# Batched attention, LoRA gated feed-forward, similarity stage, then 64 routed experts

A Trainium2 kernel in raw Bass, and a series of changes to it. Each change is traced through the code, then its result is given.

The kernel handles four batches of 512 tokens in a loop that runs on all engines, with an attention part, a feed-forward part in 11 chunks and a routing part, and a second block then runs the 64 experts. All SBUF buffers are placed by hand, and nearly every cross-engine and same-engine dependency inside a block is a semaphore count, pairs of matmuls on the tensor engine apart; most waits count from 1, and a `Chain` counts the steps of one engine. The front of a batch (norms, rotary queries and keys) is made on the vector engine in `XW`, `QA` and `QB`, three rows of `XN`, and the pool engine adds `QA` and `QB` into `QR`. The front of the next batch runs inside the current batch's feed-forward loop, next to `list_round`, which extracts sorted token keys into `LST` in 16-key rounds. The second block closes the list, turns it into the indices `IDX`, and gathers, computes and scatters rows for each expert.

## The inputs

The reference program's inputs, by name, type and shape:

~~~text
x: float32 [4, 512, 512]
ctx_512: float32 [4, 512, 128]
L0_xattn_q_norm_w: float32 [512]
L0_xattn_k_norm_w: float32 [128]
L0_xattn_w_out: float32 [512, 512]
L0_ffn_W_router: float32 [512, 8]
L0_ffn_W_gate: float32 [512, 1376]
L0_ffn_W_up: float32 [512, 1376]
L0_ffn_W_down: float32 [1376, 512]
L0_ffn_sA_gate: float32 [512, 8]
L0_ffn_sB_gate: float32 [8, 1376]
L0_ffn_sA_up: float32 [512, 8]
L0_ffn_sB_up: float32 [8, 1376]
L0_ffn_sA_down: float32 [1376, 8]
L0_ffn_sB_down: float32 [8, 512]
L0_ffn_A_gate: float32 [8, 512, 8]
L0_ffn_B_gate: float32 [8, 8, 1376]
L0_ffn_A_up: float32 [8, 512, 8]
L0_ffn_B_up: float32 [8, 8, 1376]
L0_ffn_A_down: float32 [8, 1376, 8]
L0_ffn_B_down: float32 [8, 8, 512]
L0_ffn_expert_bias: float32 [8]
L1_xattn_W_k: float32 [128, 128]
L1_xattn_b_k: float32 [128]
L1_xattn_ln_gamma: float32 [512]
L1_xattn_ln_beta: float32 [512]
L1_ffn_router_w: float32 [64, 512]
L1_ffn_w_gate: float32 [64, 512, 192]
L1_ffn_w_up: float32 [64, 512, 192]
L1_ffn_w_down: float32 [64, 192, 512]
~~~

## The kernel

This version passes the check below. Parts that the changes do not touch are left out, as marked.

~~~python
import concourse.bass as bass
from concourse import mybir
F32 = mybir.dt.float32
F32R = mybir.dt.float32r
BF16 = mybir.dt.bfloat16
U32 = mybir.dt.uint32
ALU = mybir.AluOpType
ACT = mybir.ActivationFunctionType
AX = mybir.AxisListType.X
P = 128
B, T, C = 4, 512, 512
NT = T // P
KC = C // P
H, G = 16, 4
HPG = H // G
HD = C // H
CKV = G * HD
ROT = HD // 2
E0, R0 = 8, 8
LR = R0 * (E0 + 1)
DFF = 1376
NF = -(-DFF // P)
PJ = E0 + 2 * LR
WBG = KC * 2 * P
WBU, WD = WBG + P, WBG + 2 * P
WAD = WD + C
WCOLS = WAD + LR
E1, K1, F1, CAP = 64, 8, 192, 128
FH = F1 // 2
NTOK = B * T
ROWS = NTOK + P
HROW = C + E1
ABSENT = -3.0e38
EPS_LN, EPS_RMS, EPS_SIM = 1e-5, 1e-5, 1e-6
# ... lines 35 to 41 left out
    def post(self, instruction):
        self.n += 1
        instruction.then_inc(self.sem, 1)
        return self.n
    def need(self, n):
        self.engine.wait_ge(self.sem, self.base + n)
    def end(self):
        assert self.n == self.per, (self.sem, self.n, self.per)
def build(nc, x, ctx_in, w, out, hx):
    place = {"at": 16896}
    def sb(name, shape, dt=F32):
        size = 1
        for s in shape[1:]:
            size *= s
        size = -(-size * mybir.dt.size(dt) // 32) * 32
        t = nc.alloc_sbuf_tensor_at(name, shape, dt, offset=place["at"])
        place["at"] += size
        assert place["at"] <= 229344, (name, place["at"])
        return t
    def sem(name):
        return nc.alloc_semaphore(name)
    PS = nc.alloc_psum_tensor("PS", [P, 8 * 512], F32)
    def bank(i, a=0, b=512, parts=P):
        return PS[0:parts, i * 512 + a:i * 512 + b]
# ... lines 66 to 73 left out
    KEYS = [sb(f"KEYS{i}", [E1, CAP + T]) for i in range(2)]
    LST = sb("LST", [E1, CAP])
    next8 = sb("next8", [E1, 8])
    mhalf = sb("mhalf", [P, 8])
    IDX = sb("IDX", [P, E1], U32)
# ... lines 79 to 97 left out
    X = sb("X", [P, NT, C])
    XIN = sb("XIN", [P, NT, C])
    CTX = sb("CTX", [P, NT, CKV])
    KVT = sb("KVT", [P, T])
    KV = sb("KV", [P, NT, CKV])
    V8 = sb("V8", [P, NT, HPG * (P + HD)])
    ST6 = sb("ST6", [P, NT, 6])
    MV = sb("MV", [P, NT, 2])
    sm = [sb(f"sm{i}", [P, NT]) for i in range(6)]
    XN = sb("XN", [P, NT, C])
    QR = sb("QR", [P, NT, C])
    KR = sb("KR", [P, NT, CKV])
    FST6 = sb("FST6", [P, 2 * NT, 6])
    FMV = sb("FMV", [P, 2 * NT, 2])
    fvar, finv = sb("fvar", [P, 2 * NT]), sb("finv", [P, 2 * NT])
    fvar2, fscale, fms = sb("fvar2", [P, NT]), sb("fscale", [P, NT]), sb("fms", [P, NT])
    XW, QA, QB = XN[:, 0, :], XN[:, 1, :], XN[:, 2, :]
    region = place["at"]
    OTH = sb("OTH", [P, KC, T], F32R)
    OTL = sb("OTL", [P, KC, T], F32R)
    Y = sb("Y", [P, NT, T])
    HN = sb("HN", [P, NT, HROW])
    KS = sb("KS", [P, NT, P])
    QS = [sb(f"QS{n}", [P, NT, P]) for n in range(HPG)]
    KST = sb("KST", [P, T], F32R)
    QST = [sb(f"QST{n}", [P, T], F32R) for n in range(HPG)]
    NM = sb("NM", [P, NT * HPG])
    NM2 = sb("NM2", [P, P])
    RM = sb("RM", [P, T], F32R)
    SUMS = sb("SUMS", [P, T])
    UN = sb("UN", [P, T])
    RD = sb("RD", [P, NT * HPG])
    RDB = sb("RDB", [P, NT * HPG, HD])
    PT = sb("PT", [P, 10, P * HPG])
    OT = sb("OT", [P, G, T])
# ... lines 133 to 137 left out
    XTH = sb("XTH", [P, KC, T], F32R)
    XTL = sb("XTL", [P, KC, T], F32R)
    WRAW = [sb(f"WRAW{s}", [P, WCOLS]) for s in range(2)]
    WHI = [sb(f"WHI{s}", [P, WCOLS], F32R) for s in range(2)]
    WLO = [sb(f"WLO{s}", [P, WCOLS], F32R) for s in range(2)]
    SIL = sb("SIL", [P, T])
    HID = sb("HID", [P, T])
    HH = [sb(f"HH{s}", [P, T], F32R) for s in range(2)]
    HL = [sb(f"HL{s}", [P, T], F32R) for s in range(2)]
    LG = sb("LG", [P, NT, 2, LR])
    LXH = sb("LXH", [LR, 2, T], F32R)
    LXL = sb("LXL", [LR, 2, T], F32R)
    LDH = sb("LDH", [LR, T], F32R)
    LDL = sb("LDL", [LR, T], F32R)
    r8 = [sb(f"r8_{i}", [P, NT, E0]) for i in range(4)]
    top2 = sb("top2", [P, NT, 8])
    WX = sb("WX", [P, NT, LR])
    WXT = sb("WXT", [LR, T])
    LD = sb("LD", [LR, T])
    place["at"] = region
    XTF = sb("XTF", [P, KC, T])
    OT1 = sb("OT1", [P, T])
    SC = sb("SC", [P, NT, E1])
    SR = sb("SR", [P, NT, E1])
    MK = sb("MK", [P, NT, E1])
# ... lines 163 to 177 left out
    ZR = sb("ZR", [P, HROW])
# ... lines 179 to 182 left out
    def span(e, n):
        return slice(e * n, (e + 1) * n) if isinstance(e, int) else bass.ds(e * n, n)
    def row(g):
        return slice(g, g + 1) if isinstance(g, int) else bass.ds(g, 1)
    def rows(ap, n):
        return ap.rearrange("(t p) c -> p t c", p=P)
    def bcast(ap, n):
        return ap.rearrange("(a n) -> a n", a=1).broadcast_to([P, n])
    names = ("x_loaded ctx_loaded rev_loaded f_in f_out f_dve alone_dve alone_pool alone_pe alone_sp "
# ... lines 192 to 199 left out
             "xn4_ready xT4_ps xT4_sb lgt_ps lgt_max lgt_exp mk_ready mk_ps key_ready "
             "hx_stored out_stored dve_step  g_dve g_pool list_dve").split()
    S = {n: sem(n) for n in names}
    w_loaded = [sem("w_loaded0"), sem("w_loaded1")]
    M = {n: sem("m_" + n) for n in ("idx xgt_ps xgt_sb gu_ps sil wc hm hmt_ps hmt_sb y_ps y_sb added".split())}
    scattered = sem("scattered")
    tables_loaded, setup_loaded, setup_dve, setup_act, tables_made = (sem(n) for n in (
        "tables_loaded", "setup_loaded", "setup_dve", "setup_act", "tables_made"))
    CONSTANTS = [(ident, w["ident"]), (identb, w["identb"]), (mask_qk, w["mask_qk"]), (mask_kq, w["mask_kq"]),
                 (dummy, w["dummy"]), (blockmask, w["blockmask"]), (sel_raw, w["sel"]), (wk, w["wk"]),
                 (rw, w["rw"]), (wo_raw, w["wo"]), (ac_raw, w["acat"]), (bd_raw, w["bdown"])]
    SETUP_LOADED = 16 * (len(CONSTANTS) + 4)
    DVE_B, DVE_G, POOL_G = KSTEPS["dve"], KSTEPS["g_dve"], KSTEPS["g_pool"]
    POOL_TABLES = 2
    def rotary_table(engine, kind, t):
        tab_c, tab_s, wt, c_, s_, nh = {"q": (cosw, sinw, wq_bc, cq, sq, H), "k": (cosk, sink, wkn_bc, ck, sk, G)}[kind]
        def heads(ap, a, b):
            return ap.rearrange("p (h d) -> p h d", h=nh)[:, :, a:b]
        def table(ap, a, b):
            return ap[:, t, a:b].unsqueeze(1).broadcast_to([P, nh, b - a])
        yield engine.tensor_tensor(heads(tab_c[:, t, :], 0, HD), heads(wt[:, :], 0, HD), table(c_, 0, HD), ALU.mult)
        yield engine.tensor_tensor(heads(tab_s[:, t, :], 0, ROT), heads(wt[:, :], ROT, HD), table(s_, 0, ROT), ALU.mult)
        yield engine.tensor_tensor(heads(tab_s[:, t, :], ROT, HD), heads(wt[:, :], 0, ROT), table(s_, ROT, HD), ALU.mult)
    def alone(engine, name):
        engine.sem_inc(S["alone_" + name], 1)
    def list_round(dve, n, c):
        step = Chain(dve, S["list_dve"], 6, n * 6)
        for h in range(2):
            src, dst = KEYS[h], KEYS[1 - h]
            alone(dve, "dve")
            step(dve.max(next8[:, :], src[:, :]))
            alone(dve, "dve")
            step(dve.match_replace(dst[:, :], next8[:, :], src[:, :], -1.0))
            step(dve.tensor_copy(LST[:, bass.ds(16 * c + 8 * h, 8)], next8[:, :]))
        step.end()
    MAX_UNITS = [(3, 0, 2, 0, 512), (3, 2, 2, 1024, 512), (2, 0, 2, 0, 512), (2, 2, 2, 1024, 512),
                 (1, 0, 4, 0, 256), (0, 0, 4, 1024, 128)]
    PROB_UNITS = [(0, n, 1) for n in range(HPG)] + [(1, n, 1) for n in range(HPG)] + [(2, 0, 2), (2, 2, 2), (3, 0, 4)]
    FIRST_STACKS = ((0, 4), (1, 6), (2, 7), (3, 4), (4, 6))
    ACT_STACKS, DVE_STACKS = 5 + 3 * (G - 1), 2 * (G - 1)
    MU, PU = len(MAX_UNITS), len(PROB_UNITS)
    with nc.Block() as block:
        @block.sync
        def _(sp):
# ... lines 244 to 249 left out
            for dst, src in ((cq, w["cos_q"]), (sq, w["sin_q"]), (ck, w["cos_k"]), (sk, w["sin_k"])):
                sp.dma_start(dst[:, :, :], src).then_inc(tables_loaded, 16)
            for dst, src, n in ((wq_bc, w["wq"], C), (wkn_bc, w["wkn"], CKV)):
                sp.dma_start(dst[:, :], bcast(src, n)).then_inc(tables_loaded, 16)
            for dst, src in CONSTANTS:
                sp.dma_start(dst[(slice(None),) * len(src.shape)], src).then_inc(setup_loaded, 16)
            sp.dma_start(bk_col[:, :], w["bk"].rearrange("(p a) -> p a", a=1)).then_inc(setup_loaded, 16)
            for dst, src, n in ((gam, w["gamma"], T), (bet, w["beta"], T), (ebias, w["ebias"], E0)):
                sp.dma_start(dst[:, :], bcast(src, n)).then_inc(setup_loaded, 16)
            sp.wait_ge(setup_dve, 1)
            sp.dma_start(hx[NTOK:ROWS, :], ZR[:, :]).then_inc(S["hx_stored"], 16)
            sp.dma_start(out[NTOK:ROWS, :], ZR[:, 0:C]).then_inc(S["out_stored"], 16)
# ... lines 262 to 288 left out
        def _(pool):
# ... lines 290 to 294 left out
            def front_power(fb, n):
                pool.wait_ge(S["f_in"], 1 + 2 * fb + n)
                if n == 1:
                    ins = pool.tensor_tensor(finv[:, :], fvar[:, :], mhalf[:, :], ALU.pow)
                else:
                    ins = pool.tensor_tensor(fms[:, :], fvar2[:, :], mhalf[:, 0:NT], ALU.pow)
                ins.then_inc(S["f_out"], 1)
            def front_q(fb, t):
                pool.wait_ge(S["qab_ready"], 1 + NT * fb + t + 1)
                if not isinstance(t, int):
                    alone(pool, "pool")
                pool.tensor_tensor(QR[:, row(t), :], QA.unsqueeze(1), QB.unsqueeze(1), ALU.add).then_inc(S["q_ready"], 1)
            gstep = Chain(pool, S["g_pool"], POOL_G)
            def stacks(gi, g):
                gstep.base, gstep.n = gi * POOL_G, 0
                pool.wait_ge(S["stack_T"], 1 + 5 * gi)
                kin = KR[:, :, cols(g, HD)].unsqueeze(2).broadcast_to([P, NT, 2, HD])
                ks = KS[:, :, :].rearrange("p t (r s d) -> p t r s d", r=2, s=2)
                alone(pool, "pool")
                gstep(pool.tensor_copy(ks[:, :, :, 0, :].bitcast(F32R), kin))
                alone(pool, "pool")
                pool.tensor_tensor(ks[:, :, :, 1, :], kin, ks[:, :, :, 0, :], ALU.subtract).then_inc(S["stack_ready"], 1)
                for n in range(HPG):
                    qin = QR[:, :, cols(g, P, n * HD, HD)].unsqueeze(2).broadcast_to([P, NT, 2, HD])
                    qs = QS[n][:, :, :].rearrange("p t (s r d) -> p t s r d", r=2, s=2)
                    gstep(pool.tensor_copy(qs[:, :, 0, :, :].bitcast(F32R), qin))
                    alone(pool, "pool")
                    pool.tensor_tensor(qs[:, :, 1, :, :], qin, qs[:, :, 0, :, :], ALU.subtract).then_inc(S["stack_ready"], 1)
                gstep.end()
            def values(gi, g):
                pool.wait_ge(S["pv_ps"], 1 + gi)
                alone(pool, "pool")
                diagonal = V8[:, :, :].rearrange("p t (n c) -> p t n c", c=P + HD)[:, :, :, 0:HD]
                pool.tensor_copy(diagonal, CTX[:, :, cols(g, HD)].unsqueeze(2).broadcast_to(
                    [P, NT, HPG, HD])).then_inc(S["v_ready"], 1)
            def first_group(fb):
                pool.wait_ge(S["q_ready"], 1 + NT * (fb + 1))
                pool.wait_ge(S["k_ready"], 1 + fb + 1)
                stacks(fb * G, 0)
                values(fb * G, 0)
            front_power(0, 1)
            front_power(0, 2)
            pool.wait_ge(tables_loaded, 16 * 6)
            for t in range(NT - POOL_TABLES, NT):
                for operation in rotary_table(pool, "q", t):
                    operation.then_inc(tables_made, 1)
            for t in range(NT):
                front_q(0, t)
            first_group(0)
            with pool.Fori(0, B) as b:
                def power(n):
                    pool.wait_ge(S["norm_in"], 1 + 4 * b + n)
                    pool.tensor_tensor(sm[1][:, :], sm[0][:, :], mhalf[:, 0:NT], ALU.pow).then_inc(S["norm_out"], 1)
                def split_output(gi, g):
                    pool.wait_ge(S["o_ready"], 1 + gi + 1)
                    alone(pool, "pool")
                    pool.tensor_copy(OTH[:, row(g), :], OT[:, row(g), :]).then_inc(S["oT_hi"], 1)
                    pool.wait_ge(S["oT_hi"], 1 + (G - 1) * b + g + 1)
                    alone(pool, "pool")
# ... lines 354 to 380 left out
                def two_chunks(i):
                    for d in (1, 2):
                        hidden(2 * i + d, d % 2)
                        hidden_tail(2 * i + d, d % 2)
                        if d == 1 and isinstance(i, int):
                            front_power(b + 1, 2)
                    front_q(b + 1, i)
# ... lines 388 to 400 left out
        def _(act):
            act.wait_ge(setup_loaded, SETUP_LOADED)
            for dst, src in ((woH, wo_raw), (acH, ac_raw), (sel, sel_raw)):
                act.activation(dst[:, :, :], src[:, :, :], ACT.Copy).then_inc(setup_act, 1)
            act.activation(bdH[:, :], bd_raw[:, :], ACT.Copy).then_inc(setup_act, 1)
            def first_group(fb):
                act.wait_ge(S["ctxT_ps"], 1 + fb + 1)
                act.activation(XN[:, 3, :], bank(5), ACT.Copy).then_inc(S["ctxT_sb"], 1)
                for item, bk in FIRST_STACKS:
                    if item == 3:
                        act.wait_ge(S["kvT_ps"], 1 + fb + 1)
                        act.activation(KVT[:, :], bank(5), ACT.Identity, bias=bk_col[:, 0:1]).then_inc(S["kv_act"], 1)
                    act.wait_ge(S["stack_T"], 1 + 5 * G * fb + item + 1)
                    act.activation(([KST] + QST)[item][:, :], bank(bk), ACT.Copy).then_inc(S["stack_sb_a"], 1)
                act.wait_ge(S["kv_ps"], 1 + fb + 1)
                act.activation(KV[:, :, :], bank(7).rearrange("p (t d) -> p t d", t=NT),
                               ACT.Copy).then_inc(S["kv_row"], 1)
            first_group(0)
            with act.Fori(0, B) as b:
                def stacks(gi):
                    for item, dst in ((0, KST), (1, QST[0]), (3, QST[2])):
                        act.wait_ge(S["stack_T"], 1 + 5 * gi + item + 1)
                        act.activation(dst[:, :], bank(item), ACT.Copy).then_inc(S["stack_sb_a"], 1)
                def probabilities(gi):
                    for u, (j, n0, nh) in enumerate(PROB_UNITS):
                        act.wait_ge(S["st_ps"], 1 + PU * gi + u + 1)
                        act.activation(PTj(j)[:, n0:n0 + nh, :], bank(4 + u % 2, 0, nh * (NT - j) * P).rearrange(
                            "p (n q) -> p n q", n=nh), ACT.Exp).then_inc(S["pt_ready"], 1)
                def unload(gi):
                    act.wait_ge(S["pv_ps"], 1 + gi + 1)
                    lo, hi = slice(0, P // 2), slice(P // 2, P)
                    act.wait_ge(S["sums_T"], 1 + gi)
                    act.activation(SUMS[lo, :], PS[hi, 6 * 512:7 * 512], ACT.Copy).then_inc(S["sums_sb"], 1)
                    act.activation(SUMS[hi, :], PS[lo, 7 * 512:8 * 512], ACT.Copy).then_inc(S["sums_sb"], 1)
                    act.wait_ge(S["o_ready"], 1 + gi)
                    act.activation(UN[lo, :], PS[lo, 6 * 512:7 * 512], ACT.Copy).then_inc(S["out_sb"], 1)
                    act.activation(UN[hi, :], PS[hi, 7 * 512:8 * 512], ACT.Copy).then_inc(S["out_sb"], 1)
                with act.Fori(0, G - 1) as g:
                    probabilities(b * G + g)
                    stacks(b * G + g + 1)
# ... lines 441 to 443 left out
                act.wait_ge(S["o_ready"], 1 + G * (b + 1))
                act.activation(OTH[:, G - 1, :], OT[:, G - 1, :], ACT.Copy).then_inc(S["oT_last_hi"], 1)
                act.wait_ge(S["op_ps"], 1 + NT * (b + 1))
                for t in range(NT):
                    act.wait_ge(S["xT_ps"], 1 + NT * b + t + 1)
                    act.activation(XTH[:, :, t * P:(t + 1) * P], bank(4 + t).rearrange("p (k q) -> p k q", k=KC),
                                   ACT.Copy).then_inc(S["xT_hi"], 1)
                N0, N1 = NF // 2 + 1, NF // 2
                def wg_hi(f, slot, loads):
                    act.wait_ge(w_loaded[slot], 16 * loads)
                    act.activation(WHI[slot][:, 0:WD], WRAW[slot][:, 0:WD], ACT.Copy).then_inc(S["wg_hi"], 1)
                wg_hi(0, 0, b * N0 + 1)
                act.wait_ge(S["pj_ps"], 1 + 2 * (b + 1))
                act.activation(r8[0][:, :, :], projected[:, :, 0:E0], ACT.Exp, scale=-1.0).then_inc(S["sig_ready"], 1)
                def wd_hi(slot):
                    act.activation(WHI[slot][:, WD:WCOLS], WRAW[slot][:, WD:WCOLS], ACT.Copy).then_inc(S["wd_hi"], 1)
                def silu(f):
                    act.wait_ge(S["gate_ps"], 1 + b * NF + f + 1)
                    act.wait_ge(S["hid_ready"], 1 + b * NF + f)
                    act.activation(SIL[:, :], bank(0), ACT.Silu).then_inc(S["sil_ready"], 1)
                def chunk(f, slot, next_loads):
                    if next_loads is not None:
                        act.wait_ge(S["up_ps"], 1 + b * NF + f)
                        wg_hi(f + 1, 1 - slot, next_loads)
                    if not (isinstance(f, int) and f < 2):
                        act.wait_ge(S["dn_ps"], 1 + b * NF + f - 1)
                    wd_hi(slot)
                    silu(f)
                for h in range(2):
                    act.wait_ge(S["lx_ps"], 1 + 2 * b + h + 1)
                    act.activation(LXH[:, h, :], bank(6 + h, parts=LR), ACT.Copy).then_inc(S["lx_hi"], 1)
                act.wait_ge(S["wxT_ps"], 1 + b + 1)
                act.activation(WXT[:, :], bank(3, parts=LR), ACT.Copy).then_inc(S["wxT_sb"], 1)
                chunk(0, 0, b * N1 + 1)
                with act.Fori(0, NF // 2 - 1) as i:
# ... lines 479 to 482 left out
                act.wait_ge(S["ld_ready"], 1 + b + 1)
                act.activation(LDH[:, :], LD[:, :], ACT.Copy).then_inc(S["ld_hi"], 1)
                for t in range(NT):
                    act.wait_ge(S["xT3_ps"], 1 + NT * b + t + 1)
                    act.activation(XTF[:, :, t * P:(t + 1) * P], bank(t).rearrange("p (k q) -> p k q", k=KC),
                                   ACT.Copy).then_inc(S["xT3_sb"], 1)
                act.wait_ge(S["o1_ps"], 1 + b + 1)
                act.activation(OT1[:, :], bank(4), ACT.Copy, scale=float(C) ** -0.5).then_inc(S["o1_sb"], 1)
# ... lines 491 to 495 left out
                for t in range(NT):
                    act.wait_ge(S["xT4_ps"], 1 + NT * b + t + 1)
                    act.activation(XTF[:, :, t * P:(t + 1) * P], bank(4 + t).rearrange("p (k q) -> p k q", k=KC),
                                   ACT.Copy).then_inc(S["xT4_sb"], 1)
                act.wait_ge(S["lgt_max"], 1 + b + 1)
                act.activation(SC[:, :, :], SC[:, :, :], ACT.Exp).then_inc(S["lgt_exp"], 1)
                act.wait_ge(S["lgt_exp"], 1 + b + 1)
        @block.vector
        def _(dve):
            step = Chain(dve, S["dve_step"], DVE_B)
            gstep = Chain(dve, S["g_dve"], DVE_G)
            fstep = Chain(dve, S["f_dve"], KSTEPS["f_dve"])
            def sig(instruction, name, value):
                instruction.then_inc(S[name], 1)
                dve.wait_ge(S[name], 1 + value)
            def front_norms(fb):
                fstep.base, fstep.n = fb * KSTEPS["f_dve"], 0
                dve.wait_ge(S["ctx_loaded"], 16 * (fb + 1))
                dve.wait_ge(S["x_loaded"], 16 * (fb + 1))
                alone(dve, "dve")
                for i in range(2 * NT):
                    ins = dve.bn_stats(FST6[:, i, :], CTX[:, i, :] if i < NT else XIN[:, i - NT, :])
                    if i < 2 * NT - 1:
                        ins.then_inc(S["f_dve"], 1)
                        fstep.n += 1
                    else:
                        fstep(ins)
                for i in range(2 * NT):
                    alone(dve, "dve")
                    ins = dve.bn_aggr(FMV[:, i, :], FST6[:, i, :])
                    if i < 2 * NT - 1:
                        ins.then_inc(S["f_dve"], 1)
                        fstep.n += 1
                    else:
                        fstep(ins)
                fstep(dve.tensor_tensor(fscale[:, :], FMV[:, 0:NT, 0], FMV[:, 0:NT, 0], ALU.mult))
                fstep(dve.tensor_tensor(fscale[:, :], fscale[:, :], FMV[:, 0:NT, 1], ALU.add))
                fstep(dve.tensor_scalar(fvar[:, 0:NT], fscale[:, :], EPS_RMS, None, ALU.add))
                sig(dve.tensor_scalar(fvar[:, NT:2 * NT], FMV[:, NT:2 * NT, 1], EPS_LN, None, ALU.add),
                    "f_in", 2 * fb + 1)
            def front_scales(fb):
                dve.wait_ge(S["f_out"], 1 + 2 * fb + 1)
                fstep(dve.tensor_tensor(fscale[:, :], finv[:, NT:2 * NT], finv[:, NT:2 * NT], ALU.mult))
                fstep(dve.tensor_tensor(fscale[:, :], fscale[:, :], FMV[:, NT:2 * NT, 1], ALU.mult))
                sig(dve.tensor_scalar(fvar2[:, :], fscale[:, :], EPS_RMS, None, ALU.add), "f_in", 2 * fb + 2)
                dve.wait_ge(S["f_out"], 1 + 2 * fb + 2)
                fstep(dve.tensor_tensor(fscale[:, :], finv[:, NT:2 * NT], fms[:, :], ALU.mult))
            def rotary(xm, qa, qb, tab_c, tab_s, last):
                hv = lambda ap, a, z: ap.rearrange("p (h d) -> p h d", d=HD)[:, :, a:z]
                fstep(dve.tensor_tensor(qa, xm, tab_c, ALU.mult))
                fstep(dve.tensor_tensor(hv(qb, 0, ROT), hv(xm, ROT, HD), hv(tab_s, 0, ROT), ALU.mult))
                last(dve.tensor_tensor(hv(qb, ROT, HD), hv(xm, 0, ROT), hv(tab_s, ROT, HD), ALU.mult))
            def front_q(fb, t):
                if isinstance(t, int):
                    xt, sc, mn, tc, ts = XIN[:, t, :], fscale[:, t:t + 1], FMV[:, NT + t, 0:1], cosw[:, t, :], sinw[:, t, :]
                else:
                    xt, sc, mn = (XIN[:, bass.ds(t, 1), :].rearrange("p t c -> p (t c)"), fscale[:, bass.ds(t, 1)],
                                  FMV[:, bass.ds(NT + t, 1), 0])
                    tc, ts = (tab[:, bass.ds(t, 1), :].rearrange("p t c -> p (t c)") for tab in (cosw, sinw))
                dve.wait_ge(S["q_ready"], 1 + NT * fb + t)
                fstep(dve.tensor_scalar(XW, xt, mn, sc, ALU.subtract, ALU.mult))
                rotary(XW, QA, QB, tc, ts, lambda ins: sig(ins, "qab_ready", NT * fb + t + 1))
            def front_k(fb):
                dve.wait_ge(S["q_ready"], 1 + NT * (fb + 1))
                flat = lambda ap: ap.rearrange("p t c -> p (t c)")
                fstep(dve.tensor_tensor(XW.rearrange("p (t c) -> p t c", t=NT), CTX[:, :, :],
                                        finv[:, 0:NT].unsqueeze(2).broadcast_to([P, NT, CKV]), ALU.mult))
                rotary(XW, QA, QB, flat(cosk[:, :, :]), flat(sink[:, :, :]), fstep)
                sig(dve.tensor_tensor(flat(KR[:, :, :]), QA, QB, ALU.add), "k_ready", fb + 1)
            setup = Chain(dve, setup_dve, None)
            setup(dve.memset(ZR[:, :], 0.0))
            setup(dve.memset(zrow[:, :], 0.0))
            setup(dve.memset(mhalf[:, :], -0.5))
            setup(dve.memset(V8[:, :, :], 0.0))
            for n in range(HPG):
                c0 = n * P + (n * HD + P // 2) % P
                setup(dve.memset(V8[:, :, c0:c0 + HD], 1.0))
            setup(dve.memset(LST[:, :], 0.0))
            setup(dve.memset(KEYS[0][:, CAP:CAP + T], 0.0))
            front_norms(0)
            front_scales(0)
            dve.wait_ge(tables_loaded, 16 * 6)
            for t in range(NT):
                for kind in ("k", "q") if t < NT - POOL_TABLES else ("k",):
                    for operation in rotary_table(dve, kind, t):
                        setup(operation)
            dve.wait_ge(tables_made, 3 * POOL_TABLES)
            for t in range(NT):
                front_q(0, t)
            front_k(0)
            fstep.end()
            dve.wait_ge(setup_loaded, SETUP_LOADED)
            dve.wait_ge(setup_act, 4)
            setup(dve.tensor_tensor(woL[:, :, :], wo_raw[:, :, :], woH[:, :, :], ALU.subtract))
            setup(dve.tensor_tensor(acL[:, :, :], ac_raw[:, :, :], acH[:, :, :], ALU.subtract))
            setup(dve.tensor_tensor(bdL[:, :], bd_raw[:, :], bdH[:, :], ALU.subtract))
            with dve.Fori(0, B) as b:
# ... lines 593 to 608 left out
                def variances(eps):
                    norms[0] += 1
                    sig(dve.tensor_scalar(sm[0][:, :], MV[:, :, 1], eps, None, ALU.add), "norm_in", 4 * b + norms[0])
                def layer_norm(make, name, dst, ready):
                    stats(lambda t: X[:, t, :], make, name)
                    variances(EPS_LN)
# ... lines 615 to 633 left out
                                          bank(3, 0, P).unsqueeze(1).broadcast_to([P, NT, P]), blockmask[:, :, :],
                                          ALU.mult), "rm_ready", gi + 1)
                def normalise(gi, g):
                    dve.wait_ge(S["sums_T"], 1 + gi + 1)
                    dve.wait_ge(S["inv_ps"], 1 + gi)
                    ones = bank(0).rearrange("p (t n d) -> p t n d", t=NT, n=HPG)
                    gstep(dve.reciprocal(RD[:, :].rearrange("p (t n) -> p t n", t=NT), ones[:, :, :, 0]))
                    sig(dve.tensor_copy(RDB[:, :, :], RD[:, :].unsqueeze(2).broadcast_to([P, NT * HPG, HD])),
                        "sums_inv", gi + 1)
                    dve.wait_ge(S["oT_lo"], 1 + (G - 1) * b)
                    dve.wait_ge(S["oT_last_lo"], 1 + b)
                    dve.wait_ge(S["inv_ps"], 1 + gi + 1)
                    dve.wait_ge(S["out_sb"], 1 + 2 * (gi + 1))
# ... lines 647 to 667 left out
                def x1(t):
                    dve.wait_ge(S["op_ps"], 1 + NT * b + t + 1)
                    dve.tensor_tensor(X[:, t, :], bank(2 + t), XIN[:, t, :], ALU.add).then_inc(S["x1_ready"], 1)
                layer_norm(x1, "x1_ready", XN, "xn_ready")
                for t in range(NT):
                    dve.wait_ge(S["xT_hi"], 1 + NT * b + t + 1)
                    sl = slice(t * P, (t + 1) * P)
                    sig(dve.tensor_tensor(XTL[:, :, sl], bank(4 + t).rearrange("p (k q) -> p k q", k=KC),
                                          XTH[:, :, sl], ALU.subtract), "xT_lo", NT * b + t + 1)
                def w_rest(n, slot, a, z, hi, lo):
                    dve.wait_ge(S[hi], 1 + b * NF + n + 1)
                    sig(dve.tensor_tensor(WLO[slot][:, a:z], WRAW[slot][:, a:z], WHI[slot][:, a:z], ALU.subtract),
                        lo, b * NF + n + 1)
# ... lines 681 to 705 left out
                sig(dve.tensor_tensor(LG[:, :, :, :], projected[:, :, E0:PJ].rearrange("p t (h r) -> p t h r", h=2),
                                      WX[:, :, :].unsqueeze(2).broadcast_to([P, NT, 2, LR]), ALU.mult),
                    "lg_ready", b + 1)
                def chunk(f, slot, last=False, meanwhile=lambda: None):
                    if not last:
                        w_rest(f + 1, 1 - slot, 0, WD, "wg_hi", "wg_lo")
                    w_rest(f, slot, WD, WCOLS, "wd_hi", "wd_lo")
                    meanwhile()
                    dve.wait_ge(S["sil_ready"], 1 + b * NF + f + 1)
                    dve.wait_ge(S["up_ps"], 1 + b * NF + f + 1)
                    dve.wait_ge(S["hl_ready"], 1 + b * NF + f)
                    sig(dve.tensor_tensor(HID[:, :], SIL[:, :], bank(1), ALU.mult), "hid_ready", b * NF + f + 1)
# ... lines 718 to 725 left out
                def two_chunks(i):
                    for d in (1, 2):
                        chunk(2 * i + d, d % 2)
                        if d == 1 and isinstance(i, int):
                            front_scales(b + 1)
                        list_round(dve, (NF // 2 - 1) * 2 * b + 2 * i + d - 1, 2 * i + d - 1)
                        if d == 2:
                            fstep.base, fstep.n = (b + 1) * KSTEPS["f_dve"] + fdone + i * 3, 0
                            front_q(b + 1, i)
                two_chunks(0)
                alone(dve, "dve")
                with dve.Fori(1, NF // 2 - 1) as i:
                    two_chunks(i)
                chunk(NF - 2, 1)
                fstep.base, fstep.n = (b + 1) * KSTEPS["f_dve"], fdone + 3 * NT
                front_k(b + 1)
                fstep.end()
                chunk(NF - 1, 0, last=True)
                dve.wait_ge(S["ha_ps"], 1 + b + 1)
                dve.wait_ge(S["wxT_sb"], 1 + b + 1)
                sig(dve.tensor_tensor(LD[:, :], bank(2, parts=LR), WXT[:, :], ALU.mult), "ld_ready", b + 1)
                dve.wait_ge(S["ld_hi"], 1 + b + 1)
                sig(dve.tensor_tensor(LDL[:, :], LD[:, :], LDH[:, :], ALU.subtract), "ld_lo", b + 1)
                def x2(t):
                    dve.wait_ge(S["ffn_ps"], 1 + NT * b + t + 1)
                    dve.tensor_tensor(X[:, t, :], bank(4 + t), X[:, t, :], ALU.add).then_inc(S["x2_ready"], 1)
                layer_norm(x2, "x2_ready", XN, "xn3_ready")
                stats(bank, lambda t: None, "sim_ps")
# ... lines 754 to 772 left out
                def x3(t):
                    dve.scalar_tensor_tensor(out=X[:, t, :], in0=Y[:, t, :], scalar=sm[2][:, t:t + 1],
                                             in1=X[:, t, :], op0=ALU.mult, op1=ALU.add).then_inc(S["x3_ready"], 1)
                dve.wait_ge(S["hx_stored"], 16 * (b + 1))
                layer_norm(x3, "x3_ready", HN, "xn4_ready")
# ... lines 778 to 836 left out
            def first_group(fb, o1_read):
                pe.wait_ge(S["ctx_loaded"], 16 * (fb + 1))
                for t in range(NT):
                    mm = pe.transpose(bank(5, t * P, (t + 1) * P), CTX[:, t, :], ident[:, :])
                mm.then_inc(S["ctxT_ps"], 1)
                if o1_read is not None:
                    pe.wait_ge(S["o1_sb"], o1_read)
                stack_T(fb * G, FIRST_STACKS[0:3])
                pe.wait_ge(S["ctxT_sb"], 1 + fb + 1)
                ctxT = XN[:, 3, :]
                pe.matmul(bank(5), wk[:, :], ctxT, start=True, stop=True).then_inc(S["kvT_ps"], 1)
                for i in (3, 4):
                    pe.wait_ge(S["stack_sb_a"], 1 + ACT_STACKS * fb + i - 2)
                    stack_T(fb * G, FIRST_STACKS[i:i + 1])
                pe.wait_ge(S["stack_sb_a"], 1 + ACT_STACKS * fb + 3)
                pe.wait_ge(S["kv_act"], 1 + fb + 1)
                for t in range(NT):
                    mm = pe.transpose(bank(7, t * P, (t + 1) * P), KVT[:, t * P:(t + 1) * P], ident[:, :])
                mm.then_inc(S["kv_ps"], 1)
# ... lines 856 to 1088 left out
    LT = sb("LT", [P, E1])
    lv = sb("lv", [P, E1])
    NW = NX = 12
# ... lines 1092 to 1094 left out
    XG = [sb(f"XG{s}", [P, HROW]) for s in range(NX)]
    XGT = [sb(f"XGT{s}", [P, KC, P]) for s in range(2)]
    WC = [sb(f"WC{s}", [P, 1]) for s in range(2)]
    SL = [sb(f"SL{s}", [P, F1]) for s in range(2)]
    HM = [sb(f"HM{s}", [P, F1]) for s in range(2)]
    HMT = [sb(f"HMT{s}", [FH, 2, P]) for s in range(2)]
    YE = [sb(f"YE{s}", [P, C]) for s in range(4)]
# ... lines 1102 to 1104 left out
    AHEAD = 4
# ... lines 1106 to 1114 left out
    with nc.Block() as block:
        @block.sync
        def _(sp):
            def load(e, s):
                sp.dma_start(W1[s][:, :, :], w["w1"][span(e, P), :].rearrange(
                    "p (k f) -> p k f", k=KC)).then_inc(expert_loaded[s], 16)
                sp.dma_start(W2[s][:, :, :], w["w2"][span(e, FH), :].rearrange(
                    "p (h c) -> p h c", h=2)).then_inc(expert_loaded[s], 16)
            for s in range(NW):
                load(s, s)
            def reload(e, s, r):
                sp.wait_ge(M["y_ps"], 1 + e + 1 - NW)
                alone(sp, "sp")
                sp.wait_ge(expert_loaded[s], 32 * r)
                alone(sp, "sp")
                load(e, s)
            experts(sp, reload, NW, E1)
        @block.gpsimd
        def _(pool):
            def gather(e, s):
                alone(pool, "pool")
                pool.tensor_copy(IDX1[s][:, :], IDX[:, bass.ds(e, 1)]).then_inc(M["idx"], 1)
                pool.wait_ge(M["idx"], 1 + e + 1)
                alone(pool, "pool")
                pool.indirect_dma_start(out=XG[s][:, :], out_offset=None, in_=hx,
                                        in_offset=bass.IndirectOffsetOnAxis(ap=IDX1[s][:, 0:1], axis=0),
                                        ).then_inc(gathered[s], 16)
            def scatter(e, s, first=False):
                if not first:
                    pool.wait_ge(scattered, 16 * e)
                    alone(pool, "pool")
                pool.sem_inc(M["added"], 1)
                pool.wait_ge(M["y_sb"], 1 + e + 1)
                alone(pool, "pool")
                pool.indirect_dma_start(out=out, out_offset=bass.IndirectOffsetOnAxis(ap=IDX1[s][:, 0:1], axis=0),
                                        in_=YE[s % 4][:, :], in_offset=None, compute_op=ALU.add,
                                        ).then_inc(scattered, 16)
            def expert(e, s, r):
                scatter(e, s)
                pool.wait_ge(M["hm"], 1 + e + AHEAD - NX + 1)
                gather(e + AHEAD, (s + AHEAD) % NX)
            pool.wait_ge(idx_ready, 1)
            for e in range(AHEAD):
                gather(e, e)
            for e in range(NX - AHEAD):
                scatter(e, e, first=(e == 0))
                gather(e + AHEAD, e + AHEAD)
            alone(pool, "pool")
            experts(pool, expert, NX - AHEAD, E1 - AHEAD)
            for e in range(E1 - AHEAD, E1):
                scatter(e, e % NX)
            pool.wait_ge(scattered, 16 * E1)
        @block.tensor
        def _(pe):
# ... lines 1169 to 1184 left out
            def hidden_T(e, s):
                pe.wait_ge(M["hm"], 1 + e + 1)
                pe.wait_ge(M["hmt_sb"], 1 + e)
                for h in range(2):
                    mm = pe.transpose(bank(4 + s % 2, h * P, (h + 1) * P, parts=FH), HM[s % 2][:, h * FH:(h + 1) * FH],
                                      ident[:, :])
                mm.then_inc(M["hmt_ps"], 1)
# ... lines 1192 to 1197 left out
            pe.wait_ge(lst_ready, 2)
            pe.transpose(bank(0, 0, E1), LST[:, :], ident[0:E1, 0:E1]).then_inc(lst_ps, 1)
            pe.wait_ge(idx_ready, 1)
            rows_T(0, 0, 0)
# ... lines 1202 to 1213 left out
        def _(act):
            def rows_T(e, u):
                act.wait_ge(M["xgt_ps"], 1 + e + 1)
                act.wait_ge(M["gu_ps"], 1 + e - 1 if not isinstance(e, int) or e > 1 else 1)
                act.activation(XGT[u][:, :, :], bank(u).rearrange("p (k q) -> p k q", k=KC),
                               ACT.Copy).then_inc(M["xgt_sb"], 1)
            def silu(e, u):
                act.wait_ge(M["gu_ps"], 1 + e + 1)
                act.wait_ge(M["hm"], 1 + e - 1 if not isinstance(e, int) or e > 1 else 1)
                act.activation(SL[u][:, :], bank(2 + u, 0, F1), ACT.Silu).then_inc(M["sil"], 1)
            def down(e, s):
                act.wait_ge(M["y_ps"], 1 + e + 1)
                if not isinstance(e, int) or e > 3:
                    act.wait_ge(M["added"], 1 + e - 3)
                act.activation(YE[s % 4][:, :], bank(6 + s % 2), ACT.Copy).then_inc(M["y_sb"], 1)
            rows_T(0, 0)
            silu(0, 0)
            rows_T(1, 1)
            def expert(e, s, r):
                silu(e, s % 2)
                if not (isinstance(e, int) and e == E1 - 1):
                    rows_T(e + 1, (s + 1) % 2)
                down(e - 1, (s - 1) % NW)
            for e in range(1, 5):
                expert(e, e, 0)
            experts(act, expert, 5, E1)
            down(E1 - 1, (E1 - 1) % NW)
        @block.vector
        def _(dve):
            dve.tensor_copy(KEYS[0][:, 0:CAP], LST[:, :]).then_inc(lst_ready, 1)
            dve.wait_ge(lst_ready, 1)
            done = 6 * B * (NF // 2 - 1) * 2
            step = Chain(dve, S["list_dve"], 2 * CAP // 8, done)
            for c in range(CAP // 8):
                src, dst, group = KEYS[c % 2], KEYS[1 - c % 2], LST[:, 8 * c:8 * c + 8]
                step(dve.max(group, src[:, :]))
                step(dve.match_replace(dst[:, :], group, src[:, :], -1.0))
            step.end()
            dve.memset(lv[:, :], 0.0).then_inc(lst_ready, 1)
            dve.wait_ge(lst_ps, 1)
            dve.wait_ge(lst_ready, 2)
            step = Chain(dve, S["list_dve"], 4, done + 2 * CAP // 8)
            lt = bank(0, 0, E1)
            step(dve.tensor_scalar(lv[:, :], lt, 0.0, None, ALU.is_gt))
            step(dve.tensor_scalar(LT[:, :], lt, -1.0, float(2 * NTOK), ALU.mult, ALU.add))
            step(dve.tensor_scalar(LT[:, :], LT[:, :], dummy[:, 0:1], None, ALU.subtract))
            step(dve.tensor_tensor(LT[:, :], LT[:, :], lv[:, :], ALU.mult))
            dve.tensor_scalar(IDX[:, :], LT[:, :], dummy[:, 0:1], None, ALU.add).then_inc(idx_ready, 1)
            def gated(e, s, r):
                u = s % 2
                dve.wait_ge(M["hm"], 1 + e - 1 if not isinstance(e, int) or e > 1 else 1)
                dve.tensor_copy(WC[u][:, :], XG[s][:, bass.ds(C + e, 1)]).then_inc(M["wc"], 1)
                dve.wait_ge(M["wc"], 1 + e + 1)
                dve.wait_ge(M["sil"], 1 + e + 1)
                dve.scalar_tensor_tensor(out=HM[u][:, :], in0=SL[u][:, :], scalar=WC[u][:, 0:1],
                                         in1=bank(2 + u, F1, 2 * F1), op0=ALU.mult,
                                         op1=ALU.mult).then_inc(M["hm"], 1)
            def hidden_T(e, u):
                dve.wait_ge(M["hmt_ps"], 1 + e + 1)
                dve.wait_ge(M["y_ps"], 1 + e - 1 if not isinstance(e, int) or e > 1 else 1)
                dve.tensor_copy(HMT[u][:, :, :], bank(4 + u, 0, 2 * P, parts=FH).rearrange(
                    "p (h q) -> p h q", h=2)).then_inc(M["hmt_sb"], 1)
            dve.wait_ge(gathered[0], 16)
            gated(0, 0, 0)
            def expert(e, s, r):
                hidden_T(e - 1, (s - 1) % 2)
                dve.wait_ge(gathered[s], 16 * (r + 1))
                gated(e, s, r)
            experts(dve, expert, 1, E1)
            hidden_T(E1 - 1, 1)
BY_DMA = {"x_loaded", "ctx_loaded", "hx_stored", "out_stored", "dve_step", "g_dve", "g_pool", "list_dve", "f_dve", "rev_loaded"}
KSTEPS = {"f_dve": 38, "dve": 80, "g_dve": 2, "g_pool": 5}
def shape_constants():
    import numpy as np
    p = np.arange(P)
    c = {}
    c["ident"] = np.eye(P, dtype=np.float32)
    bf = mybir.dt.np(BF16)
# ... lines 1292 to 1296 left out
    c["revt"] = np.tile(2 * NTOK - np.arange(NTOK, dtype=np.float32), (E1, 1))
# ... lines 1298 to 1348 left out
def kernel(**inputs):
# ... lines 1350 to 1354 left out
    ap = {k[3:]: nc.dram_tensor(k, v.shape, mybir.dt.from_np(v.dtype), kind="ExternalInput").ap()
          for k, v in arrays.items()}
    out = nc.dram_tensor("out", (ROWS, C), F32, kind="ExternalOutput").ap()
    hx = nc.dram_tensor("hx", (ROWS, HROW), F32, kind="Internal").ap()
# ... lines 1359 to 1362 left out
~~~

## The check

Each version is built for the chip and then run in the instruction-level simulator with its race detector on. The run must end, and the outputs must be finite and agree with the reference within bounds. A version can fail by a data race (a PSUM bank conflict among them), a semaphore race, a deadlock, NaN or inf, wrong values, a read of memory that it has not written, or a refusal by the build. The simulator fills memory that was never written with NaN and refuses most reads of bytes that still belong to an earlier tile.

## Change 1, to the kernel above

~~~diff
--- before.py
+++ after.py
@@ -112,6 +112,7 @@
     fvar, finv = sb("fvar", [P, 2 * NT]), sb("finv", [P, 2 * NT])
     fvar2, fscale, fms = sb("fvar2", [P, NT]), sb("fscale", [P, NT]), sb("fms", [P, NT])
     XW, QA, QB = XN[:, 0, :], XN[:, 1, :], XN[:, 2, :]
+    FIRST_QAB = ((QA, QB), (XN[:, 3, :], X[:, 0, :]))
     region = place["at"]
     OTH = sb("OTH", [P, KC, T], F32R)
     OTL = sb("OTL", [P, KC, T], F32R)
@@ -299,11 +300,11 @@
                 else:
                     ins = pool.tensor_tensor(fms[:, :], fvar2[:, :], mhalf[:, 0:NT], ALU.pow)
                 ins.then_inc(S["f_out"], 1)
-            def front_q(fb, t):
+            def front_q(fb, t, qab=(QA, QB)):
                 pool.wait_ge(S["qab_ready"], 1 + NT * fb + t + 1)
                 if not isinstance(t, int):
                     alone(pool, "pool")
-                pool.tensor_tensor(QR[:, row(t), :], QA.unsqueeze(1), QB.unsqueeze(1), ALU.add).then_inc(S["q_ready"], 1)
+                pool.tensor_tensor(QR[:, row(t), :], qab[0].unsqueeze(1), qab[1].unsqueeze(1), ALU.add).then_inc(S["q_ready"], 1)
             gstep = Chain(pool, S["g_pool"], POOL_G)
             def stacks(gi, g):
                 gstep.base, gstep.n = gi * POOL_G, 0
@@ -339,7 +340,7 @@
                 for operation in rotary_table(pool, "q", t):
                     operation.then_inc(tables_made, 1)
             for t in range(NT):
-                front_q(0, t)
+                front_q(0, t, FIRST_QAB[t % len(FIRST_QAB)])
             first_group(0)
             with pool.Fori(0, B) as b:
                 def power(n):
@@ -545,18 +546,16 @@
                 fstep(dve.tensor_tensor(qa, xm, tab_c, ALU.mult))
                 fstep(dve.tensor_tensor(hv(qb, 0, ROT), hv(xm, ROT, HD), hv(tab_s, 0, ROT), ALU.mult))
                 last(dve.tensor_tensor(hv(qb, ROT, HD), hv(xm, 0, ROT), hv(tab_s, ROT, HD), ALU.mult))
-            def front_q(fb, t):
+            def front_q(fb, t, qab=(QA, QB)):
                 if isinstance(t, int):
                     xt, sc, mn, tc, ts = XIN[:, t, :], fscale[:, t:t + 1], FMV[:, NT + t, 0:1], cosw[:, t, :], sinw[:, t, :]
                 else:
                     xt, sc, mn = (XIN[:, bass.ds(t, 1), :].rearrange("p t c -> p (t c)"), fscale[:, bass.ds(t, 1)],
                                   FMV[:, bass.ds(NT + t, 1), 0])
                     tc, ts = (tab[:, bass.ds(t, 1), :].rearrange("p t c -> p (t c)") for tab in (cosw, sinw))
-                dve.wait_ge(S["q_ready"], 1 + NT * fb + t)
                 fstep(dve.tensor_scalar(XW, xt, mn, sc, ALU.subtract, ALU.mult))
-                rotary(XW, QA, QB, tc, ts, lambda ins: sig(ins, "qab_ready", NT * fb + t + 1))
+                rotary(XW, *qab, tc, ts, lambda ins: sig(ins, "qab_ready", NT * fb + t + 1))
             def front_k(fb):
-                dve.wait_ge(S["q_ready"], 1 + NT * (fb + 1))
                 flat = lambda ap: ap.rearrange("p t c -> p (t c)")
                 fstep(dve.tensor_tensor(XW.rearrange("p (t c) -> p t c", t=NT), CTX[:, :, :],
                                         finv[:, 0:NT].unsqueeze(2).broadcast_to([P, NT, CKV]), ALU.mult))
@@ -566,22 +565,26 @@
             setup(dve.memset(ZR[:, :], 0.0))
             setup(dve.memset(zrow[:, :], 0.0))
             setup(dve.memset(mhalf[:, :], -0.5))
+            front_norms(0)
             setup(dve.memset(V8[:, :, :], 0.0))
+            front_scales(0)
+            setup.post(dve.memset(LST[:, :], 0.0))
+            setup.post(dve.memset(KEYS[0][:, CAP:CAP + T], 0.0))
             for n in range(HPG):
                 c0 = n * P + (n * HD + P // 2) % P
-                setup(dve.memset(V8[:, :, c0:c0 + HD], 1.0))
-            setup(dve.memset(LST[:, :], 0.0))
-            setup(dve.memset(KEYS[0][:, CAP:CAP + T], 0.0))
-            front_norms(0)
-            front_scales(0)
+                setup.post(dve.memset(V8[:, :, c0:c0 + HD], 1.0))
             dve.wait_ge(tables_loaded, 16 * 6)
             for t in range(NT):
                 for kind in ("k", "q") if t < NT - POOL_TABLES else ("k",):
                     for operation in rotary_table(dve, kind, t):
-                        setup(operation)
+                        setup.post(operation)
+            setup.need(setup.n)
             dve.wait_ge(tables_made, 3 * POOL_TABLES)
             for t in range(NT):
-                front_q(0, t)
+                if t >= len(FIRST_QAB):
+                    dve.wait_ge(S["q_ready"], 1 + t - len(FIRST_QAB) + 1)
+                front_q(0, t, FIRST_QAB[t % len(FIRST_QAB)])
+            dve.wait_ge(S["q_ready"], 1 + NT - 1)
             front_k(0)
             fstep.end()
             dve.wait_ge(setup_loaded, SETUP_LOADED)
@@ -731,6 +734,7 @@
                         list_round(dve, (NF // 2 - 1) * 2 * b + 2 * i + d - 1, 2 * i + d - 1)
                         if d == 2:
                             fstep.base, fstep.n = (b + 1) * KSTEPS["f_dve"] + fdone + i * 3, 0
+                            dve.wait_ge(S["q_ready"], 1 + NT * (b + 1) + i)
                             front_q(b + 1, i)
                 two_chunks(0)
                 alone(dve, "dve")
@@ -738,6 +742,7 @@
                     two_chunks(i)
                 chunk(NF - 2, 1)
                 fstep.base, fstep.n = (b + 1) * KSTEPS["f_dve"], fdone + 3 * NT
+                dve.wait_ge(S["q_ready"], 1 + NT * (b + 2))
                 front_k(b + 1)
                 fstep.end()
                 chunk(NF - 1, 0, last=True)
~~~

The change alternates the first batch's `front_q` between two buffer pairs, the second being `XN[:, 3, :]` and `X[:, 0, :]`, moves the `q_ready` waits to the callers, and reorders setup with fewer waits. Two things are to be checked: whether each `q_ready` wait covers the last read of the pair overwritten next, and whether no other engine touches `XN[:, 3, :]` while `front_q` uses it.

`FIRST_QAB` gives t = 0 and 2 the pair `QA, QB`, and t = 1 and 3 the second pair. `q_ready` counts from 1. Before t = 2 the vector engine waits for 2, the pool's add of t = 0; before t = 3 for 3, the add of t = 1; before `front_k(0)` for 4, the add of t = 2, which is the last reader of `QA` and `QB` there. These reuses are ordered.

`XN[:, 3, :]` has a user already: the scalar engine's `first_group(0)` runs `act.activation(XN[:, 3, :], bank(5), ACT.Copy)` once `ctxT_ps` is posted, and the tensor engine reads the row as `ctxT`. The vector engine reaches its t = 1 product into `qa` through DMA counts, its own counts, and the pool's `f_out` and `tables_made`. In the printed lines the pool waits only for `f_in` and `tables_loaded` before those posts. None of these counts follows the scalar engine's copy, so two engines write one row with no order between them, and the matmul with `wk` can read rotary products in place of the context.

Verdict: it fails with a data race.

Result: the version failed with a data race.

~~~text
RaceCondition: Single-core race (core 0)
WRITE(XN_94) without proper synchronization with prior op WRITE(XN_94) which is Activation instruction #5, but this WRITE is only synchronized with Activation instructions through #0.
Prior Instruction I-830 : ACT Activation wait:S[ctxT_ps]>=2 out=[dt.float32@XN_94_set+1536:[[2048, 128], [1, 512]]] in=[dt.float32@PS_set+2560:[[4096, 128], [1, 512]], 0, 1, 0] func=ActivationFunctionType.Copy  update:S[ctxT_sb]++1
Current Instruction I-1294 : DVE TensorTensor wait:S[f_dve]>=26 out=[dt.float32@XN_94_set+1536:[[2048, 128], [1, 512]]] in=[dt.float32@XN_94_set:[[2048, 128], [1, 512]], dt.float32@cosw_64_set+512:[[2048, 128], [1, 512]]] op=AluOpType.mult  update:S[f_dve]++1
~~~

## Change 2, to the kernel above

~~~diff
--- before.py
+++ after.py
@@ -112,6 +112,7 @@
     fvar, finv = sb("fvar", [P, 2 * NT]), sb("finv", [P, 2 * NT])
     fvar2, fscale, fms = sb("fvar2", [P, NT]), sb("fscale", [P, NT]), sb("fms", [P, NT])
     XW, QA, QB = XN[:, 0, :], XN[:, 1, :], XN[:, 2, :]
+    FIRST_QAB = ((QA, QB), (X[:, 0, :], X[:, 1, :]))
     region = place["at"]
     OTH = sb("OTH", [P, KC, T], F32R)
     OTL = sb("OTL", [P, KC, T], F32R)
@@ -299,11 +300,11 @@
                 else:
                     ins = pool.tensor_tensor(fms[:, :], fvar2[:, :], mhalf[:, 0:NT], ALU.pow)
                 ins.then_inc(S["f_out"], 1)
-            def front_q(fb, t):
+            def front_q(fb, t, qab=(QA, QB)):
                 pool.wait_ge(S["qab_ready"], 1 + NT * fb + t + 1)
                 if not isinstance(t, int):
                     alone(pool, "pool")
-                pool.tensor_tensor(QR[:, row(t), :], QA.unsqueeze(1), QB.unsqueeze(1), ALU.add).then_inc(S["q_ready"], 1)
+                pool.tensor_tensor(QR[:, row(t), :], qab[0].unsqueeze(1), qab[1].unsqueeze(1), ALU.add).then_inc(S["q_ready"], 1)
             gstep = Chain(pool, S["g_pool"], POOL_G)
             def stacks(gi, g):
                 gstep.base, gstep.n = gi * POOL_G, 0
@@ -339,7 +340,7 @@
                 for operation in rotary_table(pool, "q", t):
                     operation.then_inc(tables_made, 1)
             for t in range(NT):
-                front_q(0, t)
+                front_q(0, t, FIRST_QAB[t % len(FIRST_QAB)])
             first_group(0)
             with pool.Fori(0, B) as b:
                 def power(n):
@@ -545,18 +546,16 @@
                 fstep(dve.tensor_tensor(qa, xm, tab_c, ALU.mult))
                 fstep(dve.tensor_tensor(hv(qb, 0, ROT), hv(xm, ROT, HD), hv(tab_s, 0, ROT), ALU.mult))
                 last(dve.tensor_tensor(hv(qb, ROT, HD), hv(xm, 0, ROT), hv(tab_s, ROT, HD), ALU.mult))
-            def front_q(fb, t):
+            def front_q(fb, t, qab=(QA, QB)):
                 if isinstance(t, int):
                     xt, sc, mn, tc, ts = XIN[:, t, :], fscale[:, t:t + 1], FMV[:, NT + t, 0:1], cosw[:, t, :], sinw[:, t, :]
                 else:
                     xt, sc, mn = (XIN[:, bass.ds(t, 1), :].rearrange("p t c -> p (t c)"), fscale[:, bass.ds(t, 1)],
                                   FMV[:, bass.ds(NT + t, 1), 0])
                     tc, ts = (tab[:, bass.ds(t, 1), :].rearrange("p t c -> p (t c)") for tab in (cosw, sinw))
-                dve.wait_ge(S["q_ready"], 1 + NT * fb + t)
                 fstep(dve.tensor_scalar(XW, xt, mn, sc, ALU.subtract, ALU.mult))
-                rotary(XW, QA, QB, tc, ts, lambda ins: sig(ins, "qab_ready", NT * fb + t + 1))
+                rotary(XW, *qab, tc, ts, lambda ins: sig(ins, "qab_ready", NT * fb + t + 1))
             def front_k(fb):
-                dve.wait_ge(S["q_ready"], 1 + NT * (fb + 1))
                 flat = lambda ap: ap.rearrange("p t c -> p (t c)")
                 fstep(dve.tensor_tensor(XW.rearrange("p (t c) -> p t c", t=NT), CTX[:, :, :],
                                         finv[:, 0:NT].unsqueeze(2).broadcast_to([P, NT, CKV]), ALU.mult))
@@ -566,22 +565,26 @@
             setup(dve.memset(ZR[:, :], 0.0))
             setup(dve.memset(zrow[:, :], 0.0))
             setup(dve.memset(mhalf[:, :], -0.5))
+            front_norms(0)
             setup(dve.memset(V8[:, :, :], 0.0))
+            front_scales(0)
+            setup.post(dve.memset(LST[:, :], 0.0))
+            setup.post(dve.memset(KEYS[0][:, CAP:CAP + T], 0.0))
             for n in range(HPG):
                 c0 = n * P + (n * HD + P // 2) % P
-                setup(dve.memset(V8[:, :, c0:c0 + HD], 1.0))
-            setup(dve.memset(LST[:, :], 0.0))
-            setup(dve.memset(KEYS[0][:, CAP:CAP + T], 0.0))
-            front_norms(0)
-            front_scales(0)
+                setup.post(dve.memset(V8[:, :, c0:c0 + HD], 1.0))
             dve.wait_ge(tables_loaded, 16 * 6)
             for t in range(NT):
                 for kind in ("k", "q") if t < NT - POOL_TABLES else ("k",):
                     for operation in rotary_table(dve, kind, t):
-                        setup(operation)
+                        setup.post(operation)
+            setup.need(setup.n)
             dve.wait_ge(tables_made, 3 * POOL_TABLES)
             for t in range(NT):
-                front_q(0, t)
+                if t >= len(FIRST_QAB):
+                    dve.wait_ge(S["q_ready"], 1 + t - len(FIRST_QAB) + 1)
+                front_q(0, t, FIRST_QAB[t % len(FIRST_QAB)])
+            dve.wait_ge(S["q_ready"], 1 + NT - 1)
             front_k(0)
             fstep.end()
             dve.wait_ge(setup_loaded, SETUP_LOADED)
@@ -731,6 +734,7 @@
                         list_round(dve, (NF // 2 - 1) * 2 * b + 2 * i + d - 1, 2 * i + d - 1)
                         if d == 2:
                             fstep.base, fstep.n = (b + 1) * KSTEPS["f_dve"] + fdone + i * 3, 0
+                            dve.wait_ge(S["q_ready"], 1 + NT * (b + 1) + i)
                             front_q(b + 1, i)
                 two_chunks(0)
                 alone(dve, "dve")
@@ -738,6 +742,7 @@
                     two_chunks(i)
                 chunk(NF - 2, 1)
                 fstep.base, fstep.n = (b + 1) * KSTEPS["f_dve"], fdone + 3 * NT
+                dve.wait_ge(S["q_ready"], 1 + NT * (b + 2))
                 front_k(b + 1)
                 fstep.end()
                 chunk(NF - 1, 0, last=True)
~~~

The change alternates the first batch's `front_q` between `QA`, `QB` and the first two rows of `X`, moves the `q_ready` waits to the callers, and reorders setup with fewer waits. Two things are to be checked: whether `X[:, 0, :]` and `X[:, 1, :]` have no other user until the pool's last read, and whether each `q_ready` wait protects the pair overwritten next.

`X` is allocated before `region`, so the later layouts that restart at `region` do not overlap it. The input lands in `XIN`, which is a separate tile. In the first batch `x1(t)` writes `X[:, t, :]` whole, from `bank(2 + t)` and `XIN`, after waiting on `op_ps`. That projection needs the attention of batch 0, whose stacks the pool builds only after `pool.wait_ge(S["q_ready"], 1 + NT * (fb + 1))`, a count of 5 that includes all four adds. The pool has therefore finished with rows 0 and 1 when `x1` overwrites them.

`q_ready` counts from 1. Before t = 2 the wait is 2, the add of t = 0 from `QA, QB`; before t = 3 it is 3, the add of t = 1 from `X`. Before `front_k(0)` it is 4, the add of t = 2. In the loop, `1 + NT * (b + 1) + i` and `1 + NT * (b + 2)` equal the removed waits at `fb` = b + 1.

The posted memsets and table operations write disjoint ranges, and `setup.need(setup.n)` waits for all of them before the first `front_q`.

Verdict: it passes the check.

Result: the version passed the check.

## Change 3, on top of change 2

~~~diff
--- before.py
+++ after.py
@@ -742,7 +742,6 @@
                     two_chunks(i)
                 chunk(NF - 2, 1)
                 fstep.base, fstep.n = (b + 1) * KSTEPS["f_dve"], fdone + 3 * NT
-                dve.wait_ge(S["q_ready"], 1 + NT * (b + 2))
                 front_k(b + 1)
                 fstep.end()
                 chunk(NF - 1, 0, last=True)
@@ -1247,13 +1246,11 @@
         def _(dve):
             dve.tensor_copy(KEYS[0][:, 0:CAP], LST[:, :]).then_inc(lst_ready, 1)
             dve.wait_ge(lst_ready, 1)
-            done = 6 * B * (NF // 2 - 1) * 2
-            step = Chain(dve, S["list_dve"], 2 * CAP // 8, done)
-            for c in range(CAP // 8):
-                src, dst, group = KEYS[c % 2], KEYS[1 - c % 2], LST[:, 8 * c:8 * c + 8]
-                step(dve.max(group, src[:, :]))
-                step(dve.match_replace(dst[:, :], group, src[:, :], -1.0))
-            step.end()
+            done = B * (NF // 2 - 1) * 2
+            alone(dve, "dve")
+            with dve.Fori(0, CAP // 16) as i:
+                list_round(dve, done + i, i)
+            dve.wait_ge(S["list_dve"], 6 * (done + CAP // 16))
             dve.memset(lv[:, :], 0.0).then_inc(lst_ready, 1)
             dve.wait_ge(lst_ps, 1)
             dve.wait_ge(lst_ready, 2)
~~~

The change removes the `q_ready` wait before `front_k(b + 1)` and replaces the unrolled closing list loop by a `Fori` over `list_round`. Two things are to be checked: whether the pool's last read of `QA` and `QB` is ordered before `front_k` overwrites them, and whether the base of the `Chain` that builds `LT` equals the count `list_dve` has reached.

`front_q(b + 1, i)` runs for i = 0 to 3. Before i = 3 the vector engine waits for `1 + NT * (b + 1) + 3`, which covers the pool's adds of rows 0 to 2. It then refills `QA` and `QB`, and `qab_ready` releases the add of row 3. Next comes `chunk(NF - 2, 1)` with f = 9. Its `hl_ready` wait covers chunks 0 to 8, and the pool's `two_chunks(3)` issues `hidden(8, 0)` and `hidden_tail(8, 0)` before that add. `front_k(b + 1)` then writes `XW`, and after it `QA` from `XW` and `cosk`. The fourth `q_ready` increment is awaited nowhere on this path, so already at b = 0 `QA` is overwritten while the pool may still be reading it.

`done` is now 32 rounds, and `list_dve` reaches 6 * (32 + 8) = 240, but the `LT` chain starts at `done + 2 * CAP // 8` = 64. Its waits pass at once, which is a second fault. It lies in the second block, after all batches, so the write of `QA` is met first.

Verdict: it fails with a data race.

Result: the version failed with a data race.

~~~text
RaceCondition: Single-core race (core 0)
WRITE(XN_94) without proper synchronization with prior op READ(XN_94) which is Pool instruction #92, but this WRITE is only synchronized with Pool instructions through #91.
Prior Instruction I-731 :  PL TensorTensor out=[dt.float32@QR_95_set:R[Pool_tmp_736][[2048, 128], [1, 512]]] in=[dt.float32@XN_94_set+512:[[2048, 128], [1, 512]], dt.float32@XN_94_set+1024:[[2048, 128], [1, 512]]] op=AluOpType.add  update:S[q_ready]++1
Current Instruction I-2111 : DVE TensorTensor wait:S[f_dve]>=R[DVE_tmp_2108] out=[dt.float32@XN_94_set+512:[[2048, 128], [1, 512]]] in=[dt.float32@XN_94_set:[[2048, 128], [1, 512]], dt.float32@cosk_66_set:[[512, 128], [1, 512]]] op=AluOpType.mult  update:S[f_dve]++1
~~~

## Change 4, on top of change 2

~~~diff
--- before.py
+++ after.py
@@ -565,22 +565,24 @@
             setup(dve.memset(ZR[:, :], 0.0))
             setup(dve.memset(zrow[:, :], 0.0))
             setup(dve.memset(mhalf[:, :], -0.5))
-            front_norms(0)
-            setup(dve.memset(V8[:, :, :], 0.0))
-            front_scales(0)
             setup.post(dve.memset(LST[:, :], 0.0))
             setup.post(dve.memset(KEYS[0][:, CAP:CAP + T], 0.0))
+            setup(dve.memset(V8[:, :, :], 0.0))
             for n in range(HPG):
                 c0 = n * P + (n * HD + P // 2) % P
                 setup.post(dve.memset(V8[:, :, c0:c0 + HD], 1.0))
+            front_norms(0)
             dve.wait_ge(tables_loaded, 16 * 6)
             for t in range(NT):
                 for kind in ("k", "q") if t < NT - POOL_TABLES else ("k",):
                     for operation in rotary_table(dve, kind, t):
                         setup.post(operation)
+                if t == 0:
+                    front_scales(0)
             setup.need(setup.n)
-            dve.wait_ge(tables_made, 3 * POOL_TABLES)
             for t in range(NT):
+                if t == NT - POOL_TABLES:
+                    dve.wait_ge(tables_made, 3 * POOL_TABLES)
                 if t >= len(FIRST_QAB):
                     dve.wait_ge(S["q_ready"], 1 + t - len(FIRST_QAB) + 1)
                 front_q(0, t, FIRST_QAB[t % len(FIRST_QAB)])
~~~

The change puts the setup memsets before `front_norms(0)`, runs `front_scales(0)` after the first row of rotary tables, and delays the `tables_made` wait to the third `front_q`. Two things are to be checked: whether the first two `front_q` calls read only rows of `cosw` and `sinw` that the vector engine made, and whether `front_scales(0)` and the pool's `front_power` can always release each other.

`front_q(0, t)` reads `cosw[:, t, :]` and `sinw[:, t, :]`. With `NT` = 4 and `POOL_TABLES` = 2, the vector engine makes `"q"` rows 0 and 1 and the pool rows 2 and 3. The setup count is 10 after the memsets (3 + 2 + 1 + 4) and 28 after 12 `"k"` and 6 `"q"` operations, and `setup.need(setup.n)` waits for all 28 before t = 0. At t = 2 the wait on `tables_made` for 6 covers the pool's six posts. Each row is complete before it is read.

`front_norms(0)` ends by raising `f_in` to 2. `front_power(0, 1)` waits for that, with `mhalf` set earlier, and raises `f_out` to 2, which `front_scales(0)` awaits. The latter raises `f_in` to 3, `front_power(0, 2)` answers with `f_out` 3, and the second wait passes. The pool runs both calls before its own tables, so it needs no table from the vector engine. The `tables_loaded` wait now ahead of `front_scales(0)` needs six DMAs that stand before `sp.wait_ge(setup_dve, 1)`, so no circle forms.

Verdict: it passes the check.

Result: the version passed the check.

## Change 5, to the kernel above

~~~diff
--- before.py
+++ after.py
@@ -1242,13 +1242,11 @@
         def _(dve):
             dve.tensor_copy(KEYS[0][:, 0:CAP], LST[:, :]).then_inc(lst_ready, 1)
             dve.wait_ge(lst_ready, 1)
-            done = 6 * B * (NF // 2 - 1) * 2
-            step = Chain(dve, S["list_dve"], 2 * CAP // 8, done)
-            for c in range(CAP // 8):
-                src, dst, group = KEYS[c % 2], KEYS[1 - c % 2], LST[:, 8 * c:8 * c + 8]
-                step(dve.max(group, src[:, :]))
-                step(dve.match_replace(dst[:, :], group, src[:, :], -1.0))
-            step.end()
+            done = B * (NF // 2 - 1) * 2
+            alone(dve, "dve")
+            with dve.Fori(0, CAP // 16) as i:
+                list_round(dve, done + i, i)
+            dve.wait_ge(S["list_dve"], 6 * (done + CAP // 16))
             dve.memset(lv[:, :], 0.0).then_inc(lst_ready, 1)
             dve.wait_ge(lst_ps, 1)
             dve.wait_ge(lst_ready, 2)
~~~

The change replaces the unrolled closing list loop by a `Fori` over `list_round` and counts `done` in rounds instead of `list_dve` increments. Two things are to be checked: whether the rolled rounds leave in `KEYS` and `LST` what the unrolled steps left, and whether the base of the `Chain` that builds `LT`, `done + 2 * CAP // 8`, equals the value of `list_dve` there.

The unrolled loop took `KEYS[c % 2]` as source, wrote `KEYS[1 - c % 2]`, and filled `LST[:, 8 * c:8 * c + 8]` for c = 0 to 15. `list_round` does two such steps, h = 0 from `KEYS[0]` and h = 1 from `KEYS[1]`, and copies `next8` to column `16 * c + 8 * h`. Eight rounds give the same 16 groups and end in `KEYS[0]`. The lists agree.

`done` is now 4 * 4 * 2 = 32 rounds. Each round posts six increments, and `dve.wait_ge(S["list_dve"], 6 * (done + CAP // 16))` holds until the semaphore is 240. The later line that starts the `LT` steps still builds its `Chain` on `done + 2 * CAP // 8`, which is now 32 + 32 = 64. Its four steps wait for 65 to 68, all passed long before. The second step writes `LT` from `lt`; the third reads `LT` to subtract `dummy[:, 0:1]`, and the wait for 66 between them holds nothing back. The Trainium skill's page "VectorE: DVE Perf Modes" states that the drain after a vector instruction does not make a read after a write safe when the next instruction follows with no semaphore between them, so this read of `LT` is unordered.

Verdict: it fails with a data race.

Result: the version failed with a data race.

~~~text
RaceCondition: Single-core race (core 0)
READ(LT_3377) without proper synchronization with prior op WRITE(LT_3377) which is DVE instruction #1348, but this READ is only synchronized with DVE instructions through #1346.
Prior Instruction I-5080 : DVE TensorScalarPtr wait:S[list_dve]>=65 out=[dt.float32@LT_3377_set:[[64, 128], [1, 64]]] in=[dt.float32@PS_set:[[4096, 128], [1, 64]], -1, 4096] op0=AluOpType.mult reverse0=False op1=AluOpType.add reverse1=False apply_transpose=False is_tensor_scalar_addr=False is_scalar_tensor_tensor=False is_tensor_tensor_scan=False negate_second_output=False  update:S[list_dve]++1
[cut]
~~~
